# Edge pass: chunk loop fully unrolled, step semaphores dropped, accumulator store moved by one step

A Trainium2 kernel in raw Bass, reviewed for correctness before it was run.

## The reference

~~~python
import numpy as np
import jax
import jax.numpy as jnp
def _softmax(x, axis=-1):
    return jax.nn.softmax(x, axis=axis)
def _gelu(x):
    return jax.nn.gelu(x, approximate=True)
def _silu(x):
    return jax.nn.silu(x)
def _sigmoid(x):
    return jax.nn.sigmoid(x)
def _layernorm(x, axis=-1, eps=1e-05):
    m = jnp.mean(x, axis=axis, keepdims=True)
    v = jnp.var(x, axis=axis, keepdims=True)
    return (x - m) / jnp.sqrt(v + eps)
def _scatter_add(tgt, idx, src, axis=0):
    return tgt.at[idx].add(src)
def _segment_sum(src, seg, n):
    return jax.ops.segment_sum(src, seg, n)
kernel_name = 'mk_gnn_resnorm_d2_gnn_r32_fd6e8e'
def setup_inputs(seed: int=0):
    np.random.seed(seed)
    _w = jnp.asarray
    def _rec_inputs():
        import jax
        import jax.numpy as jnp
        _gk = jax.random.key(seed)
        x = -0.0005121 + 1.001 * jax.random.normal(jax.random.fold_in(_gk, 1), (3125, 64), jnp.float32)
        src = jax.random.randint(jax.random.fold_in(_gk, 2), (100000,), 0, 3125, jnp.int32)
        dst = jax.random.randint(jax.random.fold_in(_gk, 3), (100000,), 0, 3125, jnp.int32)
        _o = jnp.argsort(dst, stable=True)
        src = src[_o]
        dst = dst[_o]
        return (x, src, dst)
    x, src, dst = _rec_inputs()
    def _L0_gnn_setup():
        import jax, jax.numpy as jnp
        import numpy as np
        NEG_SLOPE = 0.2
        def gatv2_layer(x, src, dst, Wl, Wr, att, bias, n_nodes, heads):
            N, Din = x.shape
            Dh = Wl.shape[1] // heads
            xl = (x @ Wl).reshape(N, heads, Dh)
            xr = (x @ Wr).reshape(N, heads, Dh)
            e = jax.nn.leaky_relu(xl[src] + xr[dst], NEG_SLOPE)
            logits = jnp.einsum('ehd,hd->eh', e, att)
            m = jax.ops.segment_max(logits, dst, num_segments=n_nodes)
            a = jnp.exp(logits - m[dst])
            denom = jax.ops.segment_sum(a, dst, num_segments=n_nodes)
            alpha = a / denom[dst]
            out = jax.ops.segment_sum(alpha[:, :, None] * xl[src], dst, num_segments=n_nodes)
            return out.mean(axis=1) + bias
        key = jax.random.key(seed)
        ks = jax.random.split(key, 12)
        N, E, D, H1, H2 = (50000, 25000, 64, 8, 4)
        x = jax.random.normal(ks[0], (N, D), dtype=jnp.float32)
        edge_index = jax.random.randint(ks[1], (2, E), 0, N, dtype=jnp.int64)
        s = 1.0 / np.sqrt(D)
        W1l = jax.random.normal(ks[2], (D, H1 * D), dtype=jnp.float32) * s
        W1r = jax.random.normal(ks[3], (D, H1 * D), dtype=jnp.float32) * s
        att1 = jax.random.normal(ks[4], (H1, D), dtype=jnp.float32) * s
        b1 = jnp.zeros((D,), dtype=jnp.float32)
        W2l = jax.random.normal(ks[5], (D, H2 * D), dtype=jnp.float32) * s
        W2r = jax.random.normal(ks[6], (D, H2 * D), dtype=jnp.float32) * s
        att2 = jax.random.normal(ks[7], (H2, D), dtype=jnp.float32) * s
        b2 = jnp.zeros((D,), dtype=jnp.float32)
        return {'x': x, 'edge_index': edge_index, 'W1l': W1l, 'W1r': W1r, 'att1': att1, 'b1': b1, 'W2l': W2l, 'W2r': W2r, 'att2': att2, 'b2': b2}
    _L0_gnn_all = _L0_gnn_setup()
    _L0_gnn_in = {k: v for k, v in _L0_gnn_all.items() if k in ('W1l', 'W1r', 'att1', 'b1', 'W2l', 'W2r', 'att2', 'b2')}
    del _L0_gnn_all
    def _L1_gnn_setup():
        import jax, jax.numpy as jnp
        import numpy as np
        N = 3125
        E = 50000
        IN, HID, OUT = (64, 256, 64)
        key = jax.random.key(seed)
        ks = jax.random.split(key, 8)
        x = jax.random.normal(ks[0], (N, IN), dtype=jnp.float32)
        edge_index = jax.random.randint(ks[1], (2, E), 0, N, dtype=jnp.int64)
        def lin(k, fan_in, fan_out):
            bound = 1.0 / np.sqrt(fan_in)
            kw, kb = jax.random.split(k)
            W = jax.random.uniform(kw, (fan_in, fan_out), minval=-bound, maxval=bound, dtype=jnp.float32)
            b = jax.random.uniform(kb, (fan_out,), minval=-bound, maxval=bound, dtype=jnp.float32)
            return (W, b)
        W1, b1 = lin(ks[2], IN, HID)
        W2, b2 = lin(ks[3], HID, HID)
        W3, b3 = lin(ks[4], HID, OUT)
        return {'x': x, 'edge_index': edge_index, 'W1': W1, 'b1': b1, 'W2': W2, 'b2': b2, 'W3': W3, 'b3': b3}
    _L1_gnn_all = _L1_gnn_setup()
    _L1_gnn_in = {k: v for k, v in _L1_gnn_all.items() if k in ('W1', 'b1', 'W2', 'b2', 'W3', 'b3')}
    del _L1_gnn_all
    return {'x': x, 'src': src, 'dst': dst, 'L0_gnn_W1l': _L0_gnn_in['W1l'], 'L0_gnn_W1r': _L0_gnn_in['W1r'], 'L0_gnn_att1': _L0_gnn_in['att1'], 'L0_gnn_b1': _L0_gnn_in['b1'], 'L0_gnn_W2l': _L0_gnn_in['W2l'], 'L0_gnn_W2r': _L0_gnn_in['W2r'], 'L0_gnn_att2': _L0_gnn_in['att2'], 'L0_gnn_b2': _L0_gnn_in['b2'], 'L1_gnn_W1': _L1_gnn_in['W1'], 'L1_gnn_b1': _L1_gnn_in['b1'], 'L1_gnn_W2': _L1_gnn_in['W2'], 'L1_gnn_b2': _L1_gnn_in['b2'], 'L1_gnn_W3': _L1_gnn_in['W3'], 'L1_gnn_b3': _L1_gnn_in['b3']}
def reference(x, src, dst, L0_gnn_W1l, L0_gnn_W1r, L0_gnn_att1, L0_gnn_b1, L0_gnn_W2l, L0_gnn_W2r, L0_gnn_att2, L0_gnn_b2, L1_gnn_W1, L1_gnn_b1, L1_gnn_W2, L1_gnn_b2, L1_gnn_W3, L1_gnn_b3):
    import jax
    import jax.numpy as jnp
    def _L0_gnn_ref(x, edge_index, W1l, W1r, att1, b1, W2l, W2r, att2, b2):
        import jax, jax.numpy as jnp
        import numpy as np
        NEG_SLOPE = 0.2
        def gatv2_layer(x, src, dst, Wl, Wr, att, bias, n_nodes, heads):
            N, Din = x.shape
            Dh = Wl.shape[1] // heads
            xl = (x @ Wl).reshape(N, heads, Dh)
            xr = (x @ Wr).reshape(N, heads, Dh)
            e = jax.nn.leaky_relu(xl[src] + xr[dst], NEG_SLOPE)
            logits = jnp.einsum('ehd,hd->eh', e, att)
            m = jax.ops.segment_max(logits, dst, num_segments=n_nodes)
            a = jnp.exp(logits - m[dst])
            denom = jax.ops.segment_sum(a, dst, num_segments=n_nodes)
            alpha = a / denom[dst]
            out = jax.ops.segment_sum(alpha[:, :, None] * xl[src], dst, num_segments=n_nodes)
            return out.mean(axis=1) + bias
        N = x.shape[0]
        loops = jnp.arange(N, dtype=edge_index.dtype)
        src = jnp.concatenate([edge_index[0], loops])
        dst = jnp.concatenate([edge_index[1], loops])
        h = gatv2_layer(x, src, dst, W1l, W1r, att1, b1, N, 8)
        h = jax.nn.relu(h)
        h = gatv2_layer(h, src, dst, W2l, W2r, att2, b2, N, 4)
        return h
    def _L1_gnn_ref(x, edge_index, W1, b1, W2, b2, W3, b3):
        import jax, jax.numpy as jnp
        import numpy as np
        N = 3125
        E = 50000
        IN, HID, OUT = (64, 256, 64)
        src, dst = (edge_index[0], edge_index[1])
        agg = jax.ops.segment_sum(x[src], dst, num_segments=x.shape[0])
        h = x + agg
        h = jax.nn.relu(h @ W1 + b1)
        h = jax.nn.relu(h @ W2 + b2)
        return h @ W3 + b3
    edge_index = jnp.stack([src, dst])
    x = _layernorm(x + _L0_gnn_ref(x, edge_index, L0_gnn_W1l, L0_gnn_W1r, L0_gnn_att1, L0_gnn_b1, L0_gnn_W2l, L0_gnn_W2r, L0_gnn_att2, L0_gnn_b2), axis=-1)
    x = _layernorm(x + _L1_gnn_ref(x, edge_index, L1_gnn_W1, L1_gnn_b1, L1_gnn_W2, L1_gnn_b2, L1_gnn_W3, L1_gnn_b3), axis=-1)
    return x
_drawn_inputs = setup_inputs
def setup_inputs(seed=0):
    import zlib
    import numpy as np
    out = dict(_drawn_inputs(seed))
    spreads = {'L0_gnn_b1': (0.0, 0.1), 'L0_gnn_b2': (0.0, 0.1)}
    factors = {'L0_gnn_W1r': 64.0,
     'L0_gnn_W2r': 64.0,
     'L0_gnn_att2': 64.0,
     'L1_gnn_b1': 5.012,
     'L1_gnn_b2': 4.003}
    for name, (base, spread) in spreads.items():
        noise = np.random.default_rng([zlib.crc32(name.encode()), seed]).standard_normal(out[name].shape)
        drawn = base * np.exp(spread * noise) if base else spread * noise
        out[name] = jnp.asarray(drawn.astype(out[name].dtype))
    for name, factor in factors.items():
        out[name] = (out[name] * factor).astype(out[name].dtype)
    return out
~~~

## The kernel before

This version passed the check below.

Parts that the change does not touch are left out, as marked.

~~~python
from contextlib import ExitStack
import concourse.bass as bass
from concourse import mybir
F32 = mybir.dt.float32
BF16 = mybir.dt.bfloat16
F16 = mybir.dt.float16
I32 = mybir.dt.int32
ALU = mybir.AluOpType
ACT = mybir.ActivationFunctionType
AX = mybir.AxisListType
N, D, E = 3125, 64, 100000
HID = 256
SLOPE = 0.2
EPS = 1e-5
T = 125
G = E // T
WN = 32
NW = -(-N // WN)
Q = 4
R = 3
U = -(-(G + NW - 1) // (Q * R)) * R
UT = U * Q
SLOTS = UT * T
QT = Q * T
NT = N // T
TG = 5
BG = 3
BLK = 100
NB = UT // BLK
GQ, GR = 4, 4
GU = G // GQ
KT = G // BLK
CH = 120
BIG = 1.5e38
FAR = 1e4
XW = D + 1
PAD = NW * WN
NQ = 5
CU = Q * NQ
NCH = UT // CU
SL = NQ * T
XR = 6
S3 = 3 * D
AHEAD = (1, 3)
assert UT % CU == 0 and NCH % XR == 3 and BLK % CU == 0 and UT % BLK == 0 and N % T == 0 and E % T == 0 and U % R == 0 and NT % TG == 0 and UT // BLK % BG == 0 and G % BLK == 0 and GU % GR == 0
class Program:
    def __init__(self, ctx):
        self.ctx, self.sems = ctx, {}
class Layer:
    def __init__(self, nm, H, Wl, Wr, att, bias, x_node, x_rows, next_table, next_node, v_d, max_d, norm):
        self.nm, self.H, self.Wl, self.Wr, self.att, self.bias = nm, H, Wl, Wr, att, bias
        self.x_node, self.x_rows, self.next_table, self.next_node = x_node, x_rows, next_table, next_node
        self.v_d, self.max_d, self.norm, self.ahead = v_d, max_d, norm, AHEAD[1 if norm else 0]
class Turn:
    def __init__(self, chunk, turn, w0, w, number):
        self.chunk, self.turn, self.w0, self.w, self.number = chunk, turn, w0, w, number
    def back(self, n):
        return Turn(self.chunk, self.turn, self.w0, self.w - n, None if self.number is None else self.number - n)
    def val(self, each, more=0):
        return self.chunk * each + ((self.w - self.w0) * each + more)
    def slot(self, ring):
        return self.w % ring
    def uses(self, ring, more=1):
        return self.turn * (XR // ring) + (self.w // ring - self.w0 * (XR // ring) + more)
    def there(self):
        return self.number is None or 0 <= self.number < NCH
    def after(self, n):
        return self.number is None or self.number >= n
def fixed(c):
    return Turn(c, c // XR + c % XR, c % XR, c % XR, c)
def chunks(eng, last, body):
    for c in range(XR):
        for q in range(NQ):
            body(fixed(c), q)
    with eng.Fori(1, NCH // XR) as i:
        for w in range(XR):
            turn = Turn(eng.snap(i * XR + w), eng.snap(i + w), w, w, None)
            for q in range(NQ):
                body(turn, q)
    for c in range(NCH // XR * XR, last):
        for q in range(NQ):
            body(fixed(c), q)
def lag(turn, q, n):
    return turn.back((n - q + NQ - 1) // NQ), (q - n) % NQ
class Link:
    def __init__(self, eng, sem):
        self.eng, self.sem, self.n = eng, sem, 0
    def __call__(self, ins):
        self.n += 1
        ins.then_inc(self.sem, 1)
        self.eng.wait_ge(self.sem, self.n)
class Dma:
    def __init__(self, eng, sem):
        self.eng, self.sem, self.n = eng, sem, 0
    def start(self, out, in_, elements=False):
        self.n += 16
        self.eng.dma_start(out, in_, allow_slow_non_contiguous=elements).then_inc(self.sem, 16)
    def wait(self):
        self.eng.wait_ge(self.sem, self.n)
def peeled(eng, count, body):
    body(0, True, False)
    with eng.Fori(1, count - 1) as i:
        body(i, False, False)
    body(count - 1, False, True)
def loop3(eng, body):
    peeled(eng, U // R, body)
def sbuf(nc, ctx, name, shape, dt=F32):
    return ctx.enter_context(nc.sbuf_tensor(name, shape, dt))
def psum(nc, ctx, name, shape=(128, 512)):
    return ctx.enter_context(nc.psum_tensor(name, list(shape), F32))
def semaphore(nc, k, name):
    if name not in k.sems:
        k.sems[name] = (k.ctx if name.startswith(("L", "st_")) else k.passes).enter_context(nc.semaphore(name))
    return k.sems[name]
def clear(nc, sems):
    with nc.Block() as block:
        @block.gpsimd
        def _(pool):
# ... lines 119 to 132 left out
def build_staircase(nc, k, a, ctx0, x0):
# ... lines 134 to 137 left out
    k.win_idx = sbuf(nc, ctx0, "win_idx", [BLK, NB], I32)
    k.unit_row = sbuf(nc, ctx0, "unit_row", [128, NCH, CU + 1])
    k.row_idx = sbuf(nc, ctx0, "row_idx", [T, NT], I32)
    k.max_idx = sbuf(nc, ctx0, "max_idx", [T, NT], I32)
    k.pcol = sbuf(nc, ctx0, "pcol", [128, 1])
    k.alone = sbuf(nc, ctx0, "alone", [T, NT])
    with ExitStack() as ctx:
# ... lines 145 to 190 left out
        dlh = sbuf(nc, ctx, "dlh", [BLK, NB * T], BF16)
        lims = sbuf(nc, ctx, "lims", [2 * NCH, 2, SL])
        pres = sbuf(nc, ctx, "pres", [2 * NCH, 2, SL])
        zero = sbuf(nc, ctx, "zero", [PAD - N, S3], BF16)
        no_key = sbuf(nc, ctx, "no_key", [1, 1])
        ps = [psum(nc, ctx, f"ps_setup{i}") for i in range(4)]
        s = {n: k.setup.enter_context(nc.semaphore("st_" + n)) for n in (
            "load", "iota", "ident0", "ident", "dve", "dve2", "dve3", "store", "transposed", "pad",
            "load2", "sides", "last", "upto2", "node", "keys", "lim", "x_pad", "dloc", "dl0", "row0", "pre", "pre_dma", "below0", "below")}
        k.setup_sems = dict(s)
        s["gather"] = semaphore(nc, k, "st_gather")
        gather2 = [semaphore(nc, k, f"st_gather2_{g}") for g in range(NT // TG)]
        with nc.Block() as block:
            @block.sync
            def _(sp):
# ... lines 206 to 217 left out
                sp.wait_ge(s["dve"], 8)
                la = Dma(sp, s["last"])
                la.start(k.last_d.rearrange("(p k) -> p k", k=KT), lastd[:])
                la.wait()
# ... lines 222 to 240 left out
            def _(dve):
# ... lines 242 to 254 left out
                link(dve.tensor_scalar(node_half[:], node_i[:], 0.5, None, ALU.add))
        with nc.Block() as block:
            @block.vector
            def _(dve):
# ... lines 259 to 285 left out
            def _(act):
# ... lines 287 to 291 left out
                act.wait_ge(s["sides"], NT)
        with nc.Block() as block:
            @block.vector
            def _(dve):
# ... lines 296 to 380 left out
            def _(sp):
# ... lines 382 to 399 left out
                for j in range(Q):
                    d0.start(k.unit_row[32 * j:32 * j + 8, :, CU],
                             bass.AP(k.dl0_d.tensor, j * NQ, [[0, 8], [CU, NCH]]), elements=True)
                sp.wait_ge(s["below0"], 1)
                sp.wait_ge(s["node"], 5)
# ... lines 405 to 430 left out
def prepare_layer(nc, k, ctx, lay):
    H = lay.H
    C = H * D // 128
    FR = 128 // H
    HV = WN * H // 128
# ... lines 436 to 442 left out
    lay.head_of = sbuf(nc, ctx, lay.nm + "head_of", [128, HV * 128])
    lay.xs = [sbuf(nc, ctx, f"{lay.nm}e_xs{r}", [T, CU, XW]) for r in range(XR)]
    lay.gath = [semaphore(nc, k, f"{lay.nm}e_gath{r}") for r in range(XR)]
    lay.xw = [sbuf(nc, ctx, f"{lay.nm}e_xw{r}", [3 * WN, CU, D], BF16) for r in range(3)]
    lay.wins = [sbuf(nc, ctx, f"{lay.nm}e_wins{r}", [1, CU], I32) for r in range(2)]
    lay.ld_x = [semaphore(nc, k, f"{lay.nm}e_ld_x{r}") for r in range(3)]
    lay.ld_w = [semaphore(nc, k, f"{lay.nm}e_ld_w{r}") for r in range(2)]
    lay.node_of = sbuf(nc, ctx, lay.nm + "node_of", [128, HV * 128])
    with ExitStack() as tmp:
# ... lines 452 to 475 left out
        s = {n: semaphore(nc, k, "p_" + n) for n in (
            "load", "dve", "iota", "xx", "xT", "xT_copied", "z", "relu", "used", "lin", "part", "rest", "x3", "ones")}
        with nc.Block() as block:
            @block.sync
            def _(sp):
                list_windows(k, sp, lay, fixed(0))
                ld = Dma(sp, s["load"])
                ld.start(w_raw[0:D, :], lay.Wl)
# ... lines 484 to 492 left out
                sp.wait_ge(lay.ld_w[0], 16)
                load_windows(k, sp, lay, fixed(0))
                ld.wait()
            @block.gpsimd
            def _(pool):
# ... lines 498 to 501 left out
                pool.iota(head_i[:], [[1, HV], [0, WN], [HV, H // HV]], base=0, channel_multiplier=0).then_inc(s["iota"], 1)
                for r in range(XR):
                    pool.memset(lay.xs[r][:, :, D:XW], 1.0).then_inc(s["ones"], 1)
                pool.wait_ge(s["ones"], XR)
                def rows(u0, u1):
                    for u in range(u0, u1):
# ... lines 508 to 574 left out
            def _(pe):
                def turn(t):
                    if t >= 2:
                        pe.wait_ge(s["xT_copied"], t - 1)
                    pe.transpose(ps_t[t % 2][:, 0:T], xx[:, t, :], k.ident[0:T, 0:T]).then_inc(s["xT"], 1)
                pe.wait_ge(s["dve"], 1)
                pe.wait_ge(s["xx"], 1)
                turn(0)
                for t in range(NT):
                    if t + 1 < NT:
                        turn(t + 1)
                    pe.wait_ge(s["xT_copied"], t + 1)
                    if t == 0:
# ... lines 588 to 614 left out
def edge_pass(nc, k, lay):
    H, C, HV = lay.H, lay.C, lay.HV
    HL = H // HV
    ZR = 2
    NE = 3 * C
    VX = HV * XW
    LAST = NCH + 4
    SCALE = 2 * 128
    with ExitStack() as ctx:
# ... lines 624 to 637 left out
        fall = sbuf(nc, ctx, nm + "fall", [128, 2])
        falls = [sbuf(nc, ctx, f"{nm}falls{r}", [128, Q]) for r in range(2)]
        where = [sbuf(nc, ctx, f"{nm}where{r}", [128, HV * 128]) for r in range(2)]
        scl = [sbuf(nc, ctx, f"{nm}scl{r}", [128, HV, Q]) for r in range(2)]
        keep = [sbuf(nc, ctx, f"{nm}keep{r}", [128, HV, Q]) for r in range(2)]
        me = [sbuf(nc, ctx, f"{nm}me{r}", [T, CU, H]) for r in range(2)]
        ae = [sbuf(nc, ctx, f"{nm}ae{r}", [T, CU, H]) for r in range(2)]
        p = [sbuf(nc, ctx, f"{nm}p{r}", [T, NQ, HV, WN, HL]) for r in range(3)]
        acc = [sbuf(nc, ctx, f"{nm}acc{r}", [128, Q, VX]) for r in range(NQ)]
        ps_x = [psum(nc, ctx, f"{nm}ps_x{r}") for r in range(2)]
        ps_z = [psum(nc, ctx, f"{nm}ps_z{r}") for r in range(ZR)]
        ps_l = psum(nc, ctx, nm + "ps_l")
        ps_t = psum(nc, ctx, nm + "ps_t")
        ps_v = [psum(nc, ctx, f"{nm}ps_v{r}") for r in range(2)]
        s = {n: semaphore(nc, k, ph + n) for n in (
            "init", "sp_step", "pe_step", "dve_step", "x_ready", "xT_ready", "z_ready", "relu_done", "combined",
            "logit_ready", "logit_copied", "oht_ready", "ohc_ready", "row_ready", "scan", "less", "falls_ready", "exp", "turned",
            "left", "keep_ready", "p_ready", "v_ready", "chain")}
        xs, gath = lay.xs, lay.gath
        xw, wins, ld_x, ld_w = lay.xw, lay.wins, lay.ld_x, lay.ld_w
        ld_d = [semaphore(nc, k, f"{ph}ld_d{r}") for r in range(3)]
        ld_l = [semaphore(nc, k, f"{ph}ld_l{r}") for r in range(3)]
        m_store = [semaphore(nc, k, f"{ph}m_store{r}") for r in range(2)]
        v_store = [semaphore(nc, k, f"{ph}v_store{r}") for r in range(NQ)]
        lay.max_in = semaphore(nc, k, lay.nm + "max_in")
        GB = 16 * CU
        SCANS = Q + 6
        LEFT = 5
        def four(tile, cols):
            return tile[0:T, 0:cols * 128].rearrange("p (i j x) -> p j i x", j=Q, x=128 // Q)[:, :, :, 0:H]
        def units(tile, i0, i1):
            return tile[:].rearrange("p (j i) h -> p j i h", i=NQ)[:, :, i0:i1, :]
        with nc.Block() as block:
            @block.gpsimd
            def _(pool):
                for c in map(fixed, range(lay.ahead, NCH)):
                    if c.after(XR):
                        pool.wait_ge(s["v_ready"], c.val(CU, CU * (1 - XR)))
                    for n in range(CU):
                        u = c.val(CU, n)
                        pool.indirect_dma_start(xs[c.slot(XR)][:, n, 0:D], None, lay.x_rows,
                                                bass.IndirectOffsetOnAxis(k.src_idx[:, u:u + 1], 0)).then_inc(gath[c.slot(XR)], 16)
                for r in range(2):
                    pool.wait_ge(m_store[r], 16 * ((NCH + 1 - r) // 2))
                for i in range(NT):
                    pool.indirect_dma_start(lay.node_max[:, i, :], None, lay.max_d,
                                            bass.IndirectOffsetOnAxis(k.max_idx[:, i:i + 1], 0)).then_inc(lay.max_in, 16)
            @block.sync
            def _(sp):
                sp.wait_ge(s["init"], 8)
                def limits(c):
                    r = c.slot(3)
                    if c.after(3):
                        sp.wait_ge(s["falls_ready"], c.val(1, -2))
                    for j in range(Q):
                        at = c.val(CU * T, j * SL)
                        sp.dma_start(lim[r][32 * j:32 * j + H, 0:SL],
                                     bass.AP(k.lim_d.tensor, at, [[0, H], [1, SL]])).then_inc(ld_l[r], 16)
                        sp.dma_start(pre[r][32 * j:32 * j + H, :],
                                     bass.AP(k.pre_d.tensor, at, [[0, H], [1, SL]])).then_inc(ld_l[r], 16)
                def body(c, q):
                    if q:
                        return
                    r = c.slot(3)
                    if c.there():
                        if c.after(3):
                            sp.wait_ge(s["x_ready"], c.val(NQ, -2 * NQ))
                        if c.after(1):
                            sp.wait_ge(ld_w[c.slot(2)], c.uses(2) * 16)
                            sp.sem_inc(s["sp_step"], 1)
                            load_windows(k, sp, lay, c)
                        if c.back(-1).there():
                            list_windows(k, sp, lay, c.back(-1))
                        if c.after(3):
                            sp.wait_ge(s["oht_ready"], c.val(1, -2))
                        sp.dma_start(dlb[r][:], bass.AP(k.dloc_d.tensor, c.val(CU * T), [[0, 3 * WN], [1, CU * T]])).then_inc(ld_d[r], 16)
                    b = c.back(1)
                    if c.after(1) and b.there():
                        limits(b)
                    b = c.back(4)
                    if c.after(4) and b.there():
                        sp.wait_ge(s["left"], b.val(LEFT, 2))
                        sp.dma_start(bass.AP(lay.max_d.tensor, b.val(CU * H), [[UT * H, T], [1, CU * H]]),
                                     me[b.slot(2)][:].rearrange("p u h -> p (u h)")).then_inc(m_store[b.slot(2)], 16)
                chunks(sp, LAST, body)
                for r in range(2):
                    sp.wait_ge(m_store[r], 16 * ((NCH + 1 - r) // 2))
            @block.tensor
            def _(pe):
                def turn(c, q):
                    r = c.slot(XR)
                    if q == 0:
                        pe.wait_ge(gath[r], c.uses(XR) * GB)
                        pe.wait_ge(ld_x[c.slot(3)], c.uses(3) * 16 * CU)
                        pe.wait_ge(s["oht_ready"], c.val(1, 1))
                    if c.after(1) or q >= 2:
                        pe.wait_ge(s["xT_ready"], c.val(NQ, q - 1))
                    pe.sem_inc(s["pe_step"], 1)
                    ps = ps_x[(c.slot(2) * NQ + q) % 2]
                    for j in range(Q):
                        n = j * NQ + q
                        pe.transpose(ps[0:D, j * T:(j + 1) * T], xs[r][:, n, 0:D], k.ident[0:T, 0:T])
                    for j in range(Q):
                        n = j * NQ + q
                        ins = pe.matmul(ps[D:128, j * T:(j + 1) * T], xw[c.slot(3)][:, n, :],
                                        oht[c.slot(2)][:, n * T:(n + 1) * T], start=True, stop=True)
                    ins.then_inc(s["x_ready"], 1)
                def project(c, q, part):
                    g = c.slot(XR) * NQ + q
                    if part == 0:
                        pe.wait_ge(s["xT_ready"], c.val(NQ, q + 1))
                    if c.after(1) or C * q + part >= ZR:
                        pe.wait_ge(s["relu_done"], c.val(NQ * C, q * C + part - ZR + 1))
                    pe.matmul(ps_z[(C * g + part) % ZR][:, 0:QT], lay.w_abs[:, part * 128:(part + 1) * 128], xT[q][:],
                              start=True, stop=True).then_inc(s["z_ready"], 1)
                def reduce(c, q):
                    g = c.slot(XR) * NQ + q
                    if c.after(1) or q:
                        pe.wait_ge(s["logit_copied"], c.val(NQ, q))
                    pe.wait_ge(s["combined"], c.val(NQ * (C - 1), (q + 1) * (C - 1)))
                    for j in range(Q):
                        pe.matmul(ps_l[32 * j:32 * j + 32, 0:T], lay.w_lin[:],
                                  xT[q][:, j * T:(j + 1) * T], start=True, stop=False)
                    for j in range(Q):
                        ins = pe.matmul(ps_l[32 * j:32 * j + 32, 0:T], lay.sign_sum[:],
                                        f[g % 3][:, j * T:(j + 1) * T], start=False, stop=True)
                    ins.then_inc(s["logit_ready"], 1)
                def maxima_out(c):
                    if c.after(1):
                        pe.wait_ge(s["left"], c.val(LEFT))
                    pe.wait_ge(s["less"], c.val(1, 1))
                    pe.sem_inc(s["pe_step"], 1)
                    for i in range(4):
                        ins = pe.transpose(ps_t[0:T, i * 128:(i + 1) * 128], mx[c.slot(2)][:, i * T:(i + 1) * T], k.ident[:])
                    ins.then_inc(s["turned"], 1)
                def fifth_out(c):
                    pe.wait_ge(s["left"], c.val(LEFT, 1))
                    pe.wait_ge(s["exp"], c.val(1, 1))
                    pe.wait_ge(s["falls_ready"], c.val(1, 1))
                    pe.sem_inc(s["pe_step"], 1)
                    pe.transpose(ps_t[0:T, 0:128], mx[c.slot(2)][:, 4 * T:SL], k.ident[:])
                    pe.transpose(ps_t[0:T, 128:256], lg[c.slot(3)][:, 4 * T:SL], k.ident[:])
                    for v in range(HV):
                        ins = pe.matmul(ps_t[:, SCALE + v * Q:SCALE + (v + 1) * Q], where[c.slot(2)][:, v * 128:(v + 1) * 128],
                                        falls[c.slot(2)][:], start=True, stop=True)
                    ins.then_inc(s["turned"], 1)
                def weights_out(c):
                    pe.wait_ge(s["left"], c.val(LEFT, 4))
                    pe.sem_inc(s["pe_step"], 1)
                    for i in range(4):
                        ins = pe.transpose(ps_t[0:T, i * 128:(i + 1) * 128], lg[c.slot(3)][:, i * T:(i + 1) * T], k.ident[:])
                    ins.then_inc(s["turned"], 1)
                def sums(c, q, n):
                    u = Q * q + n
                    st = c.slot(XR) * Q + u // NQ
                    if u % NQ == 0:
                        pe.wait_ge(s["p_ready"], c.val(Q, u // NQ + 1))
                    if n % 2 == 0 and (c.after(1) or u >= 4):
                        pe.wait_ge(s["chain"], c.val(CU, u - 2))
                    for v in range(HV):
                        ins = pe.matmul(ps_v[u // 2 % 2][:, u % 2 * VX + v * XW:u % 2 * VX + (v + 1) * XW],
                                        p[st % 3][:, u % NQ, v, :, :].rearrange("e n h -> e (n h)"),
                                        xs[c.slot(XR)][:, u, :], start=True, stop=True)
                    if n % 2:
                        ins.then_inc(s["v_ready"], 2)
                pe.wait_ge(s["init"], 8)
                def body(c, q):
                    if c.there():
                        turn(c, q)
                    zc, zq = lag(c, q, 1)
                    bc, bq = lag(c, q, 15)
                    rc, rq = lag(c, q, 3)
                    for part in range(4):
                        if part % (4 // C) == 0 and (c.after(1) or q >= 1) and zc.there():
                            project(zc, zq, part // (4 // C))
                        if c.after(3) and bc.there():
                            sums(bc, bq, part)
                    if (c.after(1) or q >= 3) and rc.there():
                        reduce(rc, rq)
                    b = c.back(2)
                    if c.after(2) and b.there():
                        if q == 0:
                            maxima_out(b)
                        if q == 1:
                            fifth_out(b)
                        if q == 2:
                            weights_out(b)
                chunks(pe, LAST, body)
            @block.scalar
            def _(act):
                def copy_xT(c, q):
                    g = c.slot(XR) * NQ + q
                    act.wait_ge(s["x_ready"], c.val(NQ, q + 1))
                    if c.after(1):
                        act.wait_ge(s["logit_ready"], c.val(NQ, q - 4))
                    act.activation(xT[q][:], ps_x[g % 2][:, 0:QT], ACT.Copy).then_inc(s["xT_ready"], 1)
                def relu(c, q, part):
                    n = (c.slot(XR) * NQ + q) * C + part
                    act.wait_ge(s["z_ready"], c.val(NQ * C, q * C + part + 1))
                    if part == 0 and (c.after(1) or q >= 3):
                        act.wait_ge(s["combined"], c.val(NQ * (C - 1), (C - 1) * (q - 2)))
                    act.activation(rl[n % NE][:], ps_z[n % ZR][:, 0:QT], ACT.Relu, scale=1.0 - SLOPE).then_inc(s["relu_done"], 1)
                def copy_logit(c, q):
                    g = c.slot(XR) * NQ + q
                    act.wait_ge(s["logit_ready"], c.val(NQ, q + 1))
                    if q == 0 and c.after(3):
# ... lines 844 to 867 left out
                def store(c, q):
                    act.wait_ge(s["chain"], c.val(CU, Q * (q + 1)))
                    act.dma_start(bass.AP(lay.v_d.tensor, c.val(CU * WN * H * XW, q * Q * WN * H * XW),
                                          [[VX, 128], [WN * H * XW, Q], [1, VX]]), acc[q][:]).then_inc(v_store[q], 16)
                act.wait_ge(s["init"], 8)
                def body(c, q):
                    lc, lq = lag(c, q, 4)
                    if (c.after(1) or q >= 4) and lc.there():
                        copy_logit(lc, lq)
                    b = c.back(2)
                    if c.after(2) and b.there():
                        if q == 1:
                            leave_maxima(b)
                        if q == 2:
                            leave_fifth(b)
                        if q == 3:
                            leave_weights(b)
                    if c.there():
                        copy_xT(c, q)
                    zc, zq = lag(c, q, 1)
                    if (c.after(1) or q >= 1) and zc.there():
                        for part in range(C):
                            relu(zc, zq, part)
                    if c.after(2) and b.there() and q == 0:
                        exponentials(b)
                    vc, vq = lag(c, q, 16)
                    if (c.after(4) or c.after(3) and q) and vc.there():
                        store(vc, vq)
                chunks(act, LAST, body)
                for q in range(NQ):
                    act.wait_ge(v_store[q], 16 * NCH)
            @block.vector
            def _(dve):
                def spread_hot(c):
                    if c.after(2):
                        dve.wait_ge(s["x_ready"], c.val(NQ, -NQ))
                    dve.wait_ge(ld_d[c.slot(3)], c.uses(3) * 16)
                    dve.tensor_scalar(oht[c.slot(2)][:], dlb[c.slot(3)][:], lay.oht_node[0:3 * WN, :], None,
                                      ALU.is_equal).then_inc(s["oht_ready"], 1)
                def sum_hot(c):
                    dve.tensor_tensor(ohc[c.slot(2)][:], k.dst_local[:, bass.ds(c.val(CU), CU)].unsqueeze(2).to_broadcast([T, CU, WN]),
                                      k.node_in_window[:].unsqueeze(1).to_broadcast([T, CU, WN]),
                                      ALU.is_equal).then_inc(s["ohc_ready"], 1)
                def stage_row(c):
                    if c.after(2):
                        dve.wait_ge(s["chain"], c.val(CU, -CU))
                        dve.sem_inc(s["dve_step"], 1)
                    dve.tensor_copy(row[c.slot(2)][:], k.unit_row[:, bass.ds(c.val(1), 1), :].rearrange("p c s -> p (c s)")).then_inc(s["row_ready"], 1)
                def combine(c, q, part):
                    g = c.slot(XR) * NQ + q
                    dve.wait_ge(s["relu_done"], c.val(NQ * C, C * q + part + 1))
                    if part == 1 and (c.after(1) or q >= 3):
                        dve.wait_ge(s["logit_ready"], c.val(NQ, q - 2))
                    if part > 1:
                        dve.wait_ge(s["combined"], c.val(NQ * (C - 1), (C - 1) * q + part - 1))
                    dve.scalar_tensor_tensor(out=f[g % 3][:], in0=rl[(C * g + part) % NE][:], scalar=lay.sign[:, part:part + 1],
                                             in1=rl[(C * g) % NE][:] if part == 1 else f[g % 3][:],
                                             op0=ALU.mult, op1=ALU.add).then_inc(s["combined"], 1)
                def scan_done(c, n):
                    return c.val(SCANS, n)
                def forward(c):
                    r = c.slot(3)
# ... lines 930 to 932 left out
                def carry(c):
                    r = c.slot(3)
                    for j in range(Q):
                        here = slice(32 * j, 32 * j + 32)
                        there = slice(32 * ((j + 1) % Q), 32 * ((j + 1) % Q) + 32)
                        to = cin[c.slot(2) if j < Q - 1 else (c.slot(2) + 1) % 2]
                        dve.wait_ge(s["scan"], scan_done(c, 1 + j))
                        dve.scalar_tensor_tensor(out=to[there, :], in0=pre[r][here, SL - 1:SL], scalar=cin[c.slot(2)][here, :],
                                                 in1=fw[here, SL - 1:SL], op0=ALU.min, op1=ALU.max).then_inc(s["scan"], 1)
                def backward(c):
# ... lines 943 to 974 left out
                def weigh(c, j):
                    n = c.slot(XR) * Q + j
                    if j == 0:
                        dve.wait_ge(s["left"], c.val(LEFT, LEFT))
                        dve.wait_ge(s["ohc_ready"], c.val(1, 1))
                    if c.after(1) or j >= 3:
                        dve.wait_ge(s["v_ready"], c.val(CU, NQ * (j - 2)))
                    us = slice(j * NQ, (j + 1) * NQ)
# ... lines 983 to 986 left out
                def run(c, q, n):
                    u = Q * q + n
                    to = acc[q][:, n, :]
                    prev = acc[q][:, n - 1, :] if n else acc[(q + NQ - 1) % NQ][:, Q - 1, :]
                    if n == 0 and c.after(1):
                        dve.wait_ge(v_store[q], c.val(16))
                    if u == 0:
                        dve.wait_ge(s["keep_ready"], c.val(1, 1))
                    if u % 2 == 0:
                        dve.wait_ge(s["v_ready"], c.val(CU, u + 2))
                    if c.after(1) or u:
                        dve.wait_ge(s["chain"], c.val(CU, u))
                    if u % NQ:
                        ins = dve.scalar_tensor_tensor(out=to, in0=prev, scalar=row[c.slot(2)][:, u:u + 1],
                                                       in1=ps_v[u // 2 % 2][:, u % 2 * VX:(u % 2 + 1) * VX], op0=ALU.mult, op1=ALU.add)
                    else:
                        for v in range(HV):
                            x = slice(v * XW, (v + 1) * XW)
# ... lines 1005 to 1007 left out
                    ins.then_inc(s["chain"], 1)
                dve.memset(acc[NQ - 1][:, Q - 1, :], 0.0).then_inc(s["init"], 1)
                dve.memset(cin[0][:], -BIG).then_inc(s["init"], 1)
                for r in range(3):
                    dve.memset(lim[r][:], -BIG).then_inc(s["init"], 1)
                    dve.memset(pre[r][:], -BIG).then_inc(s["init"], 1)
                dve.wait_ge(s["init"], 8)
                spread_hot(fixed(0))
                def body(c, q):
                    cc, cq = lag(c, q, 2)
                    bc, bq = lag(c, q, 15)
                    mix = (c.after(1) or q >= 2) and cc.there()
                    add = c.after(3) and bc.there()
                    one, two, three = c.back(1), c.back(2), c.back(3)
                    has1 = c.after(1) and one.there()
                    has2 = c.after(2) and two.there()
                    has3 = c.after(3) and three.there()
                    for n in range(Q):
                        if mix and 1 <= n < C:
# ... lines 1027 to 1033 left out
                        if q == 1 and n == 1 and has3:
                            weigh(three, 2)
                        if q == 1 and n == 3 and c.back(-1).there():
                            spread_hot(c.back(-1))
                        if q == 2 and n == 1 and has3:
# ... lines 1039 to 1054 left out
                        if q == 4 and n == 3 and has1:
                            stage_row(one)
                chunks(dve, LAST, body)
def merge_nodes(nc, k, lay, finish):
    H = lay.H
    CK = H // 2
    with ExitStack() as tmp:
# ... lines 1062 to 1078 left out
        s = {n: semaphore(nc, k, ph + n) for n in (
            "load", "coef", "weighted", "exp", "agg", "turned", "copied", "proj", "mean", "back", "out", "fin", "finb", "store")}
        gather = [semaphore(nc, k, f"{nm}gather{g}") for g in range(NT // TG)]
        with nc.Block() as block:
            @block.gpsimd
            def _(pool):
# ... lines 1085 to 1165 left out
            def _(pe):
                pe.wait_ge(s["load"], 48)
                def turn(t):
                    pe.wait_ge(s["agg"], t // TG + 1)
                    if t >= 2:
# ... lines 1171 to 1222 left out
def neighbour_sums(nc, k, a, table, x_node):
    EN = 8
    EW = -(-N // EN)
    TURNS = 60
    GR_U = 16
    PU = Q * TURNS
    EU = GR_U * TURNS
    assert PU + EU >= G + EW - 1 and GR_U * EN == 128 and EW <= Q * NW
    PAIRS = GR_U // 2
    HR, CR, SR, PQ = 8, 3, 4, 4
    BU = GR_U * SR
    EB = EU // BU
    KEYS = NT * EN
    PB = -(-PU // BLK)
    W4 = WN * D // Q
    AT = [0, 0, 0, 5, 9, 13, 17, 21, NT]
    with ExitStack() as octx:
# ... lines 1240 to 1246 left out
        s = {n: semaphore(nc, k, nm + n) for n in (
            "iota", "load", "before", "part", "rest", "dve", "split", "picked", "hot", "counted", "left",
            "summed", "reduced", "ohn_ready", "p_summed", "p_left", "win_summed", "blk_used", "agg_a", "agg_b", "agg_store")}
        with ExitStack() as ctx:
# ... lines 1251 to 1282 left out
            HALF = EU // 2
# ... lines 1284 to 1381 left out
        with ExitStack() as ctx:
# ... lines 1383 to 1396 left out
            gath = [semaphore(nc, k, f"{nm}gath{r}") for r in range(PQ)]
            stored = [semaphore(nc, k, f"{nm}stored{r}") for r in range(SR)]
            p_stored = [semaphore(nc, k, f"{nm}p_stored{r}") for r in range(PQ)]
            blk_in = [semaphore(nc, k, f"{nm}blk_in{r}") for r in range(2)]
            load = [semaphore(nc, k, f"{nm}load{b}") for b in range(PB)]
            GB = 16 * Q
            in_block = lambda b: slice(0, min(BLK, PU - b * BLK))
            with nc.Block() as block:
# ... lines 1405 to 1415 left out
                def _(sp):
# ... lines 1417 to 1428 left out
                    def load_rows(b):
                        last = min((b + 1) * BLK, PU) // Q
                        for p in range(PQ):
                            sp.wait_ge(p_stored[p], 16 * (-(-(last - p) // PQ)))
                        c = in_block(b)
                        sp.dma_start(blocks[c, b, :], k.sum_d.rearrange("(u n) d -> u (n d)", n=WN)[b * BLK:b * BLK + c.stop, :]).then_inc(load[b], 16)
# ... lines 1435 to 1561 left out
def dense_layers(nc, k, a, out, x_node):
    KC = HID // 128
    BW = 500
    with ExitStack() as tmp:
# ... lines 1566 to 1583 left out
        s = {n: semaphore(nc, k, nm + n) for n in (
            "load", "agg", "added", "turned", "copied", "product", "relu", "mm3", "out", "fin", "finb", "store")}
        blocks = [(n0, min(BW, N - n0)) for n0 in range(0, N, BW)]
        NBK = len(blocks)
        steps = [(1, 0)] + [st for b in range(1, NBK) for st in ((1, b), (2, b - 1))] + [(2, NBK - 1)]
        relus = lambda layer, b: KC * (steps.index((layer, b)) + 1)
        with nc.Block() as block:
# ... lines 1591 to 1628 left out
            def _(pe):
                def turn(t):
                    pe.wait_ge(s["added"], t // TG + 1)
                    if t >= 2:
# ... lines 1633 to 1682 left out
def build(nc, a, out):
# ... lines 1684 to 1686 left out
    def dram(name, shape, dt=F32):
        return nc.dram_tensor(name, shape, dt, kind="Internal").ap()
# ... lines 1689 to 1743 left out
_INS = ["x", "src", "dst", "L0_gnn_W1l", "L0_gnn_W1r", "L0_gnn_att1", "L0_gnn_b1", "L0_gnn_W2l", "L0_gnn_W2r",
        "L0_gnn_att2", "L0_gnn_b2", "L1_gnn_W1", "L1_gnn_b1", "L1_gnn_W2", "L1_gnn_b2", "L1_gnn_W3", "L1_gnn_b3"]
def kernel(**inputs):
# ... lines 1747 to 1752 left out
    for name in _INS:
        arr = np.ascontiguousarray(inputs[name])
        arrays[f"in_{name}_dram"] = arr
        args[name] = nc.dram_tensor(f"in_{name}_dram", arr.shape, _mybir.dt.from_np(arr.dtype),
                                    kind="ExternalInput").ap()
    out = nc.dram_tensor("out_dram", (N, D), _mybir.dt.float32, kind="ExternalOutput").ap()
# ... lines 1759 to 1762 left out
~~~

## The change

The edge pass ran its 45 chunks as six peeled chunks, a runtime loop over the middle and a peeled tail, with wait values and addresses computed in registers. This version emits every chunk at build time, so `Turn` holds only a chunk number and all its waits, slots and offsets become constants. The `sp_step`, `pe_step` and `dve_step` increments, which no visible wait reads, are removed. The ScalarE store of `acc` moves from 16 to 17 steps behind, so ScalarE waits less on VectorE's running sums.

~~~diff
--- before.py
+++ after.py
@@ -51,34 +51,26 @@
         self.nm, self.H, self.Wl, self.Wr, self.att, self.bias = nm, H, Wl, Wr, att, bias
         self.x_node, self.x_rows, self.next_table, self.next_node = x_node, x_rows, next_table, next_node
         self.v_d, self.max_d, self.norm, self.ahead = v_d, max_d, norm, AHEAD[1 if norm else 0]
 class Turn:
-    def __init__(self, chunk, turn, w0, w, number):
-        self.chunk, self.turn, self.w0, self.w, self.number = chunk, turn, w0, w, number
+    def __init__(self, number):
+        self.number = number
     def back(self, n):
-        return Turn(self.chunk, self.turn, self.w0, self.w - n, None if self.number is None else self.number - n)
+        return Turn(self.number - n)
     def val(self, each, more=0):
-        return self.chunk * each + ((self.w - self.w0) * each + more)
+        return self.number * each + more
     def slot(self, ring):
-        return self.w % ring
+        return self.number % ring
     def uses(self, ring, more=1):
-        return self.turn * (XR // ring) + (self.w // ring - self.w0 * (XR // ring) + more)
+        return self.number // ring + more
     def there(self):
-        return self.number is None or 0 <= self.number < NCH
+        return 0 <= self.number < NCH
     def after(self, n):
-        return self.number is None or self.number >= n
+        return self.number >= n
 def fixed(c):
-    return Turn(c, c // XR + c % XR, c % XR, c % XR, c)
+    return Turn(c)
 def chunks(eng, last, body):
-    for c in range(XR):
-        for q in range(NQ):
-            body(fixed(c), q)
-    with eng.Fori(1, NCH // XR) as i:
-        for w in range(XR):
-            turn = Turn(eng.snap(i * XR + w), eng.snap(i + w), w, w, None)
-            for q in range(NQ):
-                body(turn, q)
-    for c in range(NCH // XR * XR, last):
+    for c in range(last):
         for q in range(NQ):
             body(fixed(c), q)
 def lag(turn, q, n):
     return turn.back((n - q + NQ - 1) // NQ), (q - n) % NQ
@@ -649,9 +641,9 @@
         ps_l = psum(nc, ctx, nm + "ps_l")
         ps_t = psum(nc, ctx, nm + "ps_t")
         ps_v = [psum(nc, ctx, f"{nm}ps_v{r}") for r in range(2)]
         s = {n: semaphore(nc, k, ph + n) for n in (
-            "init", "sp_step", "pe_step", "dve_step", "x_ready", "xT_ready", "z_ready", "relu_done", "combined",
+            "init", "x_ready", "xT_ready", "z_ready", "relu_done", "combined",
             "logit_ready", "logit_copied", "oht_ready", "ohc_ready", "row_ready", "scan", "less", "falls_ready", "exp", "turned",
             "left", "keep_ready", "p_ready", "v_ready", "chain")}
         xs, gath = lay.xs, lay.gath
         xw, wins, ld_x, ld_w = lay.xw, lay.wins, lay.ld_x, lay.ld_w
@@ -703,9 +695,8 @@
                         if c.after(3):
                             sp.wait_ge(s["x_ready"], c.val(NQ, -2 * NQ))
                         if c.after(1):
                             sp.wait_ge(ld_w[c.slot(2)], c.uses(2) * 16)
-                            sp.sem_inc(s["sp_step"], 1)
                             load_windows(k, sp, lay, c)
                         if c.back(-1).there():
                             list_windows(k, sp, lay, c.back(-1))
                         if c.after(3):
@@ -731,9 +722,8 @@
                         pe.wait_ge(ld_x[c.slot(3)], c.uses(3) * 16 * CU)
                         pe.wait_ge(s["oht_ready"], c.val(1, 1))
                     if c.after(1) or q >= 2:
                         pe.wait_ge(s["xT_ready"], c.val(NQ, q - 1))
-                    pe.sem_inc(s["pe_step"], 1)
                     ps = ps_x[(c.slot(2) * NQ + q) % 2]
                     for j in range(Q):
                         n = j * NQ + q
                         pe.transpose(ps[0:D, j * T:(j + 1) * T], xs[r][:, n, 0:D], k.ident[0:T, 0:T])
@@ -765,26 +755,23 @@
                 def maxima_out(c):
                     if c.after(1):
                         pe.wait_ge(s["left"], c.val(LEFT))
                     pe.wait_ge(s["less"], c.val(1, 1))
-                    pe.sem_inc(s["pe_step"], 1)
                     for i in range(4):
                         ins = pe.transpose(ps_t[0:T, i * 128:(i + 1) * 128], mx[c.slot(2)][:, i * T:(i + 1) * T], k.ident[:])
                     ins.then_inc(s["turned"], 1)
                 def fifth_out(c):
                     pe.wait_ge(s["left"], c.val(LEFT, 1))
                     pe.wait_ge(s["exp"], c.val(1, 1))
                     pe.wait_ge(s["falls_ready"], c.val(1, 1))
-                    pe.sem_inc(s["pe_step"], 1)
                     pe.transpose(ps_t[0:T, 0:128], mx[c.slot(2)][:, 4 * T:SL], k.ident[:])
                     pe.transpose(ps_t[0:T, 128:256], lg[c.slot(3)][:, 4 * T:SL], k.ident[:])
                     for v in range(HV):
                         ins = pe.matmul(ps_t[:, SCALE + v * Q:SCALE + (v + 1) * Q], where[c.slot(2)][:, v * 128:(v + 1) * 128],
                                         falls[c.slot(2)][:], start=True, stop=True)
                     ins.then_inc(s["turned"], 1)
                 def weights_out(c):
                     pe.wait_ge(s["left"], c.val(LEFT, 4))
-                    pe.sem_inc(s["pe_step"], 1)
                     for i in range(4):
                         ins = pe.transpose(ps_t[0:T, i * 128:(i + 1) * 128], lg[c.slot(3)][:, i * T:(i + 1) * T], k.ident[:])
                     ins.then_inc(s["turned"], 1)
                 def sums(c, q, n):
@@ -889,10 +876,10 @@
                         for part in range(C):
                             relu(zc, zq, part)
                     if c.after(2) and b.there() and q == 0:
                         exponentials(b)
-                    vc, vq = lag(c, q, 16)
-                    if (c.after(4) or c.after(3) and q) and vc.there():
+                    vc, vq = lag(c, q, 17)
+                    if (c.after(4) or c.after(3) and q >= 2) and vc.there():
                         store(vc, vq)
                 chunks(act, LAST, body)
                 for q in range(NQ):
                     act.wait_ge(v_store[q], 16 * NCH)
@@ -910,9 +897,8 @@
                                       ALU.is_equal).then_inc(s["ohc_ready"], 1)
                 def stage_row(c):
                     if c.after(2):
                         dve.wait_ge(s["chain"], c.val(CU, -CU))
-                        dve.sem_inc(s["dve_step"], 1)
                     dve.tensor_copy(row[c.slot(2)][:], k.unit_row[:, bass.ds(c.val(1), 1), :].rearrange("p c s -> p (c s)")).then_inc(s["row_ready"], 1)
                 def combine(c, q, part):
                     g = c.slot(XR) * NQ + q
                     dve.wait_ge(s["relu_done"], c.val(NQ * C, C * q + part + 1))
~~~

## The check

The check is the build for the chip, then a run in the instruction-level simulator with its race detector on. The run must end, and the outputs must be finite and agree with the reference within bounds. The ways it can end:

A. it passes
B. a data race: two accesses to the same memory (SBUF, PSUM or DRAM) that nothing orders, a PSUM bank conflict among them
C. a semaphore race: a wait that different increments can meet, or an increment or clear that is not ordered with a wait and can change what the wait sees
D. deadlock or hang: instructions wait on each other for ever, whether the build finds the cycle, the simulator stops, or the run times out
E. NaN or inf turns up in an output or on the way
F. wrong values: finite, but they differ from the reference by more than the check allows
G. a read of memory that was never written or still holds another tile's data, or an access out of bounds
H. the build refuses the kernel: no space, an operand or instruction that the hardware rules do not allow, or a check of the builder such as low-precision accumulation
I. the chip stops the program with an error

## The review, before the run

Constants: UT = 900, CU = 20, NCH = 45, NQ = 5, XR = 6, LAST = 49. A step is 5·chunk + q, and the steps run from 0 to 244.

**`Turn` arithmetic.** The old `fixed(c)` gives `uses(ring)` = (c//6)(6/ring) + (c%6)//ring + 1. That equals c//ring + 1 for rings 2, 3 and 6, the ones visible in the code. `val` reduces to number·each + more, also after `back`. Expressions on `slot(XR)` keep their residues: 30 mod 3 for `f`, 30C mod 3C for `rl`, and 24 mod 3 for `p`. The old version already ran chunks 0–5 and 42–48 through `fixed`, so large constant waits and offsets are already exercised. Safe.

**Guards.** In the old loop `after` and `there` were always true. Now they use the number. A lagged turn can reach number 2 or 3 at chunk 6, where the new `after` may be false. Skipping there is the meaning the peeled head already had. `c.back(-1).there()` stays true up to chunk 43. Safe.

**Store, counts.** `lag(c, q, 17)` gives chunk c−4, q 3 at q = 0, and chunk c−3, q 0 at q = 2. The guard `c.after(3) and q >= 2` starts at step 17, which is item 0. The last item, 224, is stored at step 241, chunk 48, q 1, inside LAST. All 225 stores are issued, 45 per `v_store[q]`, matching `act.wait_ge(v_store[q], 16 * NCH)`.

**Store, order.** The DMA reads `acc[q]` after `act.wait_ge(s["chain"], c.val(CU, Q * (q + 1)))`, which covers all four units of the item. The next writer waits `dve.wait_ge(v_store[q], c.val(16))` at n = 0. Only one store per `v_store[q]` can be in flight, so another DMA cannot meet a wait early. The read of `prev` during the store is read against read.

**Store, cycle.** `run` for item x is at VectorE step x+15. Its buffer's earlier item, x−5, is now stored at ScalarE step x+12, three steps before. While mixing, VectorE at step s already waits for the `relu` at ScalarE step s−1, hence for all of ScalarE step s−2. The new dependency on s−3 therefore adds no back edge. ScalarE's store at step t waits for VectorE step t−2. In the tail there is no `combine`, and the store still waits only on earlier steps. No deadlock found.

**Removed increments.** No visible code waits on the three semaphores, so they order nothing. The remaining question is whether they carried waits the next instruction cannot take. `prepare_layer` already runs `sp.wait_ge(lay.ld_w[0], 16)` straight into `load_windows`, and a constant `xT_copied` wait straight into `pe.transpose`. `run` at u = 0 places four waits before one VectorE operation. With every value constant, these forms have precedents. An uncovered `s["dve_step"]` in an omitted line would fail the build, but none is visible.

**`turn`, `maxima_out`, `fifth_out`, `weights_out`.** All real waits remain: `gath`, `ld_x`, `oht_ready`, `xT_ready`, `less`, `left`, `exp`, `falls_ready`. `ps_x`, `ps_t` and their banks keep the same protection. The Trainium skill's TensorE page says weight loads may move ahead of matmuls in flight, but no wait that guards a stationary operand was removed.

**`stage_row`.** `row[c.slot(2)]` is rewritten after `chain` ≥ 20(c−1), which covers chunks up to c−2, the last readers of that slot. Safe.

**`wins`, `xw`, `dlb`.** `list_windows(c+1)` still follows `load_windows(c)` on the same queue with ring 2. The `x_ready` and `oht_ready` guards are untouched. The skill's DMA page asks for one semaphore per slot in flight, and these rings keep that.

**Size.** There are now 49 body copies instead of 19 per engine and layer, perhaps a few hundred instructions each. The executed work is unchanged apart from fewer register operations. Repeated `load_windows` calls could press on registers, but the old head and tail already repeated them many times.

**Numerics and initialisation.** No operand, dtype, memset or reduction order changes.

The place that deserves least trust is the bare wait-to-instruction path in `turn` and `load_windows`, since the helper's body is not shown.

Chances: A 0.82, B 0.04, C 0.03, D 0.04, E 0.005, F 0.015, G 0.01, H 0.035, I 0.005.

Forecast: A

## The result

The version passed the check. It also gave the right result on a Trainium2 chip.

## An earlier try

An earlier version of this change failed with a data race:

~~~text
RaceCondition: Single-core race (core 0)
WRITE(L1_v_d) without proper synchronization with prior op WRITE(L1_v_d) that updates e_v_store4 to 720, but this WRITE only waited on e_v_store4 >= 704. Both are SDMA packets (numbered per (queue, engine) ring, over the whole run, in the order their producers registered them): prior is packets on HWDGE queue of Activation (qActDynamicHW) engines 0,1,2,3,4,5,6,7,8,9,10,11,12,13,14,15 (#224 on engine 0); current is packets on HWDGE queue of Activation (qActDynamicHW) engines 0,1,2,3,4,5,6,7,8,9,10,11,12,13,14,15 (#225 on engine 0): same ring (engine 0), but no packet from #224 up to (not includ [cut]
Prior Instruction I-31199 : ACT DMACopy wait:S[e_chain]>=900 out=[dt.float32@L1_v_d_set+14909440:[[130, 128], [16640, 4], [1, 130]]] in=[dt.float32@L1_e_acc4_set:[[520, 128], [130, 4], [1, 130]]] queue=qActDynamicHW mode=Copy oob_is_err=True cce_op=AluOpType.bypass single_packet=False ant_dge_precooked=True  update:S[e_v_store4]+=16
[cut]
~~~

From that version to this one:

~~~diff
--- before.py
+++ after.py
@@ -875,19 +875,18 @@
                     if (c.after(1) or q >= 1) and zc.there():
                         for part in range(C):
                             relu(zc, zq, part)
                     if c.after(2) and b.there() and q == 0:
                         exponentials(b)
                     vc, vq = lag(c, q, 17)
                     if (c.after(4) or c.after(3) and q >= 2) and vc.there():
                         store(vc, vq)
                 chunks(act, LAST, body)
-                store(fixed(NCH - 1), NQ - 1)
                 for q in range(NQ):
                     act.wait_ge(v_store[q], 16 * NCH)
             @block.vector
             def _(dve):
                 def spread_hot(c):
                     if c.after(2):
                         dve.wait_ge(s["x_ready"], c.val(NQ, -NQ))
                     dve.wait_ge(ld_d[c.slot(3)], c.uses(3) * 16)
                     dve.tensor_scalar(oht[c.slot(2)][:], dlb[c.slot(3)][:], lay.oht_node[0:3 * WN, :], None,
~~~

## Which parts matter

Each of these was run through the same check:

- the change without its part at lines 653 to 707 (from `"init", "sp_step", "pe_step", "dve_step", "x_ready", "xT_ready", "z_re`) of the kernel before: passed the check

## Why

The riskiest edit is the one that moves the store of `acc`, and the earlier try bears on it directly.

**Which steps store.** UT = 900, CU = 20 and NCH = 45, so there are 225 items of four units, and `LAST = NCH + 4` gives 245 steps. `lag(c, q, 17)` stores item x at step x+17. The first, item 0, falls at chunk 3, q 2, which is what `c.after(3) and q >= 2` admits. The last, item 224, falls at step 241, chunk 48, q 1, inside `range(last)`. Each `v_store[q]` therefore gets 45 stores, exactly `act.wait_ge(v_store[q], 16 * NCH)`, which is 720.

**The earlier try.** It had `store(fixed(NCH - 1), NQ - 1)` after the loop, which issues item 224 a second time. The tool's prior write has offset 14909440. With VX = 130 (H = 8), a unit is 32·8·65 = 16640 elements, and 16640·896 is that offset: chunk 44, q 4. It waited for `chain` at 900 and raised `v_store4` to 720.

The duplicate waits for the same `chain` value. About `v_store4`, that value carries only what VectorE learned from `dve.wait_ge(v_store[q], c.val(16))`, which is 16·44 = 704. Nothing ordered it after the first store, so two DMAs wrote the same bytes of `L1_v_d`. Removing that one line is the whole difference to the version that passes.

**What orders the normal stores.** ScalarE waits `act.wait_ge(s["chain"], c.val(CU, Q * (q + 1)))`, so all four units of the item are written. VectorE refills `acc[q]` for item x+5 only after its `v_store[q]` wait. That refill is at VectorE step x+20, the store at ScalarE step x+17 and the sums at VectorE step x+15. Both waits look back in step order, and the passing run found no deadlock. Each `v_store[q]` has one store in flight. A `q >= 3` in the guard would have skipped item 0. VectorE's wait for `v_store[0]` at 16 before item 5 could then be met only by the store of item 5, which itself waits for the sums of item 5, so the pass would hang there (not run). Keeping the old `q` would have been harmless, because `lag(3, 1, 17)` gives chunk −1 and `there()` rejects it (not run).

**The unrolled arithmetic.** `uses` becomes `number // ring + more`. For rings 2, 3 and 6 this equals what the old `fixed(c)` computed, and `val` reduces to number·each + more. A `uses` one too low would let `turn` pass its `gath` or `ld_x` wait one batch early (not run). The slots shown do not change, because `number` and the old `w` differ by a multiple of XR = 6, which the rings 2, 3 and 6 divide.

**The step increments.** No wait shown reads `sp_step`, `pe_step` or `dve_step`, and the real waits that stood before each increment remain. The run that keeps the semaphore names and the `sp_step` increment also passed, so dropping `sp_step` is neither needed nor harmful. For `pe_step` and `dve_step` the passing version shows that they are not needed.

**Not settled.** The runs do not separate the unrolling from the move to lag 17. The purpose of the step increments in the runtime loop is not shown. Neither is the effect on speed.

## On a chip

This version also gave the right result on a Trainium2 chip, so the simulator's verdict on correctness held there, which rests on the reported run. What stays open is whether an interleaving that did not occur would break it, and what the longer instruction streams cost in instruction fetch; nothing shown measures either.

## The review in hindsight

The forecast was right. The deciding step was the store count: "The last item, 224, is stored at step 241, chunk 48, q 1, inside LAST. All 225 stores are issued, 45 per `v_store[q]`". That is the count the earlier try got wrong, since it added a 226th store after the loop.

The cycle check was also sound. Placing the store three steps before the buffer's next writer and two steps after its sums gives the order of both waits.

The place named as least trusted, the bare waits in `turn` and `load_windows`, turned out not to matter. `load_windows` passed with and without the `sp_step` increment before it, and `turn` passed without `pe_step`. The one slip on record was in the tail of the store, which the review closed by arithmetic but did not rank highest.

## What to carry to other kernels

When the lag of a pipelined store changes, count its first and last item against the loop's range before adding or removing a drain after the loop. A store issued twice, with no wait for the first copy's completion before the second, is a race on its DRAM destination even though both copies carry the same data, because a wait of both copies for the same value of the producer does not order one after the other. The Trainium skill's DMA page says that the ordering a kernel author has between two DMAs is the full count of the first one's completion semaphore, and that sharing a queue is no substitute, so check that some wait covers the earlier store's own increment.
